# A change to a kernel

A Trainium2 kernel in Tile for eight cores. Each change is traced through the code before it is run; then its result is given, and at the end why.

## The inputs

From the reference program:

~~~python
kernel_name = 'mk_perceiver_d1_seqx_r4_5c6122'
~~~

The reference program's inputs, by name, type and shape, before any split over the cores:

~~~text
x: bfloat16 [8, 64, 256]
ctx_1024: bfloat16 [8, 1601, 256]
L0_xattn_Wq: bfloat16 [256, 256]
L0_xattn_bq: bfloat16 [256]
L0_xattn_Wk: bfloat16 [256, 256]
L0_xattn_bk: bfloat16 [256]
L0_xattn_Wv: bfloat16 [256, 256]
L0_xattn_bv: bfloat16 [256]
L0_xattn_Wo: bfloat16 [256, 256]
L0_xattn_bo: bfloat16 [256]
L0_attn_key: bfloat16 [4, 512, 256]
L0_attn_value: bfloat16 [4, 512, 256]
L0_attn_in_proj_weight: bfloat16 [768, 256]
L0_attn_out_proj_weight: bfloat16 [256, 256]
L0_ffn_Wg: bfloat16 [256, 8]
L0_ffn_bg: bfloat16 [8]
L0_ffn_W1: bfloat16 [8, 256, 1024]
L0_ffn_b1: bfloat16 [8, 1024]
L0_ffn_W2: bfloat16 [8, 1024, 256]
L0_ffn_b2: bfloat16 [8, 256]
~~~

## The kernel

This version passes the check below.

~~~python
from concourse import mybir
from concourse.libnrt import PhysicalAddress, get_dma_mask_from_physical, logical_to_physical_core_id
BF = mybir.dt.bfloat16
F32 = mybir.dt.float32
ACT = mybir.ActivationFunctionType
ALU = mybir.AluOpType
AX = mybir.AxisListType
NCH = 13
GROUPS = ([0], [1, 2, 3], [4], [5, 6], [7], [8], [9, 10], [11, 12])
VGROUPS = ([0], [1, 2], [3, 4], [5, 6], [7, 8], [9, 10], [11, 12])
def input_shard_spec():
    b = (("core_a", "core_b", "hbm"), None, None)
    return {"x": b, "ctx_1024": b}
def kernel(tc, ins, outs):
    nc = tc.nc
    out = outs[0]
    with (
        tc.sbuf_pool(name="const", bufs=1) as cp,
        tc.sbuf_pool(name="big", bufs=1) as bp,
        tc.sbuf_pool(name="work", bufs=3) as wp,
        tc.psum_pool(name="ps", bufs=1) as psum,
    ):
        body(tc, nc, ins, out, cp, bp, wp, psum)
def kp_of(ch):
    return 128 if ch < 12 else 65
def body(tc, nc, ins, out, cp, bp, wp, psum):
    V, S, P, T, D = nc.vector, nc.scalar, nc.gpsimd, nc.tensor, nc.sync
    order = tc.manual_schedule(engines={T.engine, V.engine, S.engine, P.engine})
    order.__enter__()
    wz = cp.tile([128, 128], BF, name="wz")
    V.memset(wz[:], 0.0)
    bqk = cp.tile([128, 2, 256], BF, name="bqk")
    V.memset(bqk[:], 0.0)
    ident = cp.tile([128, 128], BF, name="ident")
    V.memset(ident[:], 0.0)
    ones = cp.tile([128, 128], BF, name="ones")
    V.memset(ones[:], 1.0)
    bmask = cp.tile([128, 8, 64], BF, name="bmask")
    V.memset(bmask[:], 0.25)
    eps = cp.tile([128, 1], F32, name="eps")
    V.memset(eps[:], 1e-5)
    va, va_t = {}, {}
    for sub in VGROUPS:
        t = bp.tile([128, 2, 16, 17], BF, name=f"va{sub[0]}")
        V.memset(t[:, :, :, 16:17], 1.0)
        va_t[sub[0]] = t
        for i, ch in enumerate(sub):
            va[ch] = t[:, i]
    b2 = cp.tile([128, 256], BF, name="b2")
    V.memset(b2[:], 0.0)
    b1 = cp.tile([128, 8, 128], BF, name="b1")
    V.memset(b1[:], 0.0)
    def load_t(name, ap):
        t = bp.tile([128, 2, ap.shape[0]], BF, name=name)
        D.dma_start_transpose(out=t[:], in_=ap)
        return t
    x_sb = bp.tile([64, 256], BF, name="x_sb")
    D.dma_start(out=x_sb[:], in_=ins["x"][0])
    wk = bp.tile([128, 2, 256], BF, name="wk")
    P.dma_start(out=wk[:], in_=ins["L0_xattn_Wk"].rearrange("(c p) i -> p c i", p=128))
    wq = bp.tile([128, 2, 256], BF, name="wq")
    S.dma_start(out=wq[:], in_=ins["L0_xattn_Wq"].rearrange("(c p) i -> p c i", p=128))
    P.affine_select(out=ident[:], in_=ident[:], compare_op=ALU.not_equal, fill=1.0, base=0,
                    pattern=[[-1, 128]], channel_multiplier=1)
    P.dma_start(out=bqk[0:1, 0].rearrange("o (j a d) -> o j a d", a=2, d=16), in_=ins["L0_xattn_bq"].rearrange("(o a j d) -> o j a d", o=1, a=2, d=16))
    P.dma_start(out=bqk[0:1, 1].rearrange("o (j a d) -> o j a d", a=2, d=16), in_=ins["L0_xattn_bk"].rearrange("(o a j d) -> o j a d", o=1, a=2, d=16))
    bv = cp.tile([128, 256], BF, name="bv")
    P.dma_start(out=bv[:], in_=ins["L0_xattn_bv"].rearrange("(o d) -> o d", o=1).to_broadcast([128, 256]))
    S.preload_act_table_set("natural_log_exp_and_others")
    cin = ins["ctx_1024"][0]
    ctxT = {}
    lateT = {}
    ctxT[0] = load_t("ctxT0", cin[0:512])
    wvT = load_t("wvT", ins["L0_xattn_Wv"][:, :])
    ctxT[4] = load_t("ctxT4", cin[512:1024])
    ctxT[8] = bp.tile([128, 2, 592], BF, name="ctxT8")
    D.dma_start_transpose(out=ctxT[8][:, :, 0:576], in_=cin[1024:1600])
    with nc.allow_non_contiguous_dma(reason="the last key, transposed"):
        D.dma_start(out=ctxT[8][:, :, 576:577], in_=cin[1600:1601].rearrange("o (k p) -> p k o", p=128))
    w1, w2 = [], []
    def load_w1(e):
        a = bp.tile([128, 2, 1024], BF, name=f"w1_{e}")
        D.dma_start(out=a[:], in_=ins["L0_ffn_W1"][e].rearrange("(k p) h -> p k h", p=128))
        w1.append(a)
    def load_w2(e):
        a = bp.tile([128, 8, 256], BF, name=f"w2_{e}")
        D.dma_start(out=a[:], in_=ins["L0_ffn_W2"][e].rearrange("(j p) d -> p j d", p=128))
        w2.append(a)
    lateT["woT"] = load_t("woT", ins["L0_xattn_Wo"][:, :])
    load_w1(0)
    load_w2(0)
    wiT = load_t("wiT", ins["L0_attn_in_proj_weight"][:, :])
    load_w1(1)
    load_w2(1)
    lateT["wo2T"] = load_t("wo2T", ins["L0_attn_out_proj_weight"][:, :])
    for load in (load_w1, load_w2):
        for e in range(2, 8):
            load(e)
    P.affine_select(out=bmask[:], in_=bmask[:], compare_op=ALU.is_ge, fill=0.0, base=0,
                    pattern=[[-16, 8], [0, 64]], channel_multiplier=1)
    P.affine_select(out=bmask[:], in_=bmask[:], compare_op=ALU.is_ge, fill=0.0, base=15,
                    pattern=[[16, 8], [0, 64]], channel_multiplier=-1)
    rings = {"s": ["s0", "s1", "s2", "s3"], "m": ["m0", "m1", "m2"]}
    state = {"first": True, "safe": False}
    chk = cp.tile([128, 2, 8], F32, name="chk")
    def bank(dtype=F32, cols=512):
        tag = rings["m"].pop(0)
        rings["m"].append(tag)
        return psum.tile([128, cols], dtype, tag=tag, name="mbank")
    def copy(eng, o, i):
        if eng is S:
            S.activation(o, i, ACT.Copy)
        else:
            eng.tensor_copy(o, i)
    def transpose_w(src, name, engs):
        dst = bp.tile([128, 2, 256], BF, name=name)
        def part(k):
            ps = bank(BF, 256)
            for c in range(2):
                T.transpose(ps[:, c * 128:(c + 1) * 128], src[:, c, k * 128:(k + 1) * 128], ident[:])
            copy(engs[k], dst[:, k].rearrange("p (j a d) -> p a j d", a=2, d=16), ps[:].rearrange("p (a j d) -> p a j d", a=2, d=16))
        return dst, part
    def warm(n, dst=None):
        if state["safe"]:
            return
        if dst is None:
            ps = bank(F32, 128)
            for _ in range(n):
                T.matmul(ps[:], wz[:], wz[:], start=True, stop=True)
        else:
            for _ in range(n):
                T.matmul(dst[:, 0:128], wz[:], wz[:], start=False, stop=False, skip_group_check=True)
    def stats(xin):
        st = wp.tile([64, 6], F32, tag="st", name="st")
        V.bn_stats(st[:], xin)
        mv = wp.tile([64, 2], F32, tag="mv", name="mv")
        V.bn_aggr(mv[:], st[:])
        lv = wp.tile([64, 1], F32, tag="lv", name="lv")
        S.activation(lv[:], mv[:, 1:2], ACT.Ln, bias=eps[0:64])
        rs = wp.tile([64, 1], F32, tag="rs", name="rs")
        S.activation(rs[:], lv[:], ACT.Exp, scale=-0.5)
        xc = wp.tile([64, 256], BF, tag="xc", name="xc")
        V.tensor_scalar(xc[:], xin, mv[:, 0:1], None, op0=ALU.subtract)
        dg = wp.tile([64, 64], BF, tag="dg", name="dg")
        V.tensor_scalar(dg[:], ident[0:64, 0:64], rs[:], None, op0=ALU.mult)
        return xc, dg
    def xpose(xc_dg, name, dup=False, dst=None, split=False):
        xc, dg = xc_dg
        ps = bank(F32, 128)
        pv = ps[:].rearrange("p (k t) -> p k t", k=2)
        for k in range(2):
            T.matmul(pv[:, k], xc[:, k * 128:(k + 1) * 128], dg[:], start=True, stop=True)
        xT = bp.tile([128, 2, 64], BF, name=name)[:] if dst is None else dst
        if split:
            for k in range(2):
                V.tensor_copy(xT[:, k], pv[:, k])
        else:
            V.tensor_copy(xT, pv)
        if not dup:
            return xT
        xd = bp.tile([128, 2, 2, 64], BF, name=name + "d")
        S.activation(xd[:], pv.unsqueeze(2).to_broadcast([128, 2, 2, 64]), ACT.Copy)
        return xT, xd
    def attend_out(a, which, wT, X, before):
        V.reciprocal(chk[:, which], a[:, :, 0, 16])
        oz = []
        for i in range(2):
            o = wp.tile([128, 8, 16], BF, tag="oz", name="oz")
            V.tensor_tensor(o[:], a[:, :, i, 0:16], chk[:, which].unsqueeze(2).to_broadcast([128, 8, 16]), op=ALU.mult)
            oz.append(o)
        before()
        for i in range(2):
            ps = bank(F32, 64)
            T.matmul(ps[:], oz[i][:].rearrange("p j d -> p (j d)"), ident[:, 64 * i:64 * i + 64], start=True, stop=True)
            copy((S, V)[i], oT[i][:, 0:64], ps[:])
        if X is None:
            X = psum.tile([128, 512], F32, tag="acc", name="X")
            T.matmul(X[:, 256:512], i2[:], xbo[:], start=True, stop=False, skip_group_check=True)
        for i in range(2):
            T.matmul(X[:, 256:512], oT[i][:], wT[:, i], start=False, stop=False, skip_group_check=True)
        return X
    KT, KTg = {}, {}
    def keysT(ch, k, n):
        g = min(ch // 4 * 4, 8)
        return ctxT[g][:, k, (ch - g) * 128:(ch - g) * 128 + n]
    acc = psum.tile([128, 8, 2, 17], F32, tag="acc", name="acc")
    def next_s():
        tag = rings["s"].pop(0)
        rings["s"].append(tag)
        return psum.tile([128, 512], F32, tag=tag, name="s")
    bkf = cp.tile([128, 2], F32, name="bkf")
    def note(chs, c, t):
        KTg[chs[0], c] = t
        for i, ch in enumerate(chs):
            KT[ch, c] = t[:, 128 * i:128 * i + kp_of(ch)]
    def g_keys2(chs):
        n = sum(kp_of(ch) for ch in chs)
        ps = bank(F32, 2 * n)
        pv = ps[:].rearrange("p (c n) -> p c n", c=2)
        for c in range(2):
            for k in range(2):
                T.matmul(pv[:, c], wkT[:, k, c * 128:(c + 1) * 128], keysT(chs[0], k, n), start=(k == 0), stop=(k == 1))
        t = bp.tile([128, 2, n], BF, name=f"KT{chs[0]}")
        V.tensor_tensor(t[:], pv, bkf[:].unsqueeze(2).to_broadcast([128, 2, n]), op=ALU.add)
        for c in range(2):
            note(chs, c, t[:, c])
    def g_keys(chs, c, eng, ps=None, wait=False):
        n = sum(kp_of(c) for c in chs)
        ps = bank() if ps is None else ps
        for k in range(2):
            T.matmul(ps[:, 0:n], wkT[:, k, c * 128:(c + 1) * 128], keysT(chs[0], k, n), start=(k == 0), stop=(k == 1))
        t = bp.tile([128, n], BF, name=f"KT{chs[0]}_{c}")
        note(chs, c, t[:])
        def evacuate():
            if eng is S:
                S.activation(t[:], ps[:, 0:n], ACT.Identity, bias=bkf[:, c:c + 1])
            else:
                V.tensor_tensor(t[:], ps[:, 0:n], bkf[:, c:c + 1].to_broadcast([128, n]), op=ALU.add)
        if wait:
            return evacuate
        evacuate()
    def g_values(sub):
        ps = bank()
        pv = ps[:].rearrange("p (j h d) -> p j h d", j=2, d=16)
        for j, ch in enumerate(sub):
            for k in range(2):
                T.matmul(ps[0:kp_of(ch), j * 256:(j + 1) * 256], keysT(ch, k, kp_of(ch)), wvT[:, k], start=(k == 0), stop=(k == 1))
        for j, n in ((0, 1), (1, 1)) if sub[-1] == 12 else ((0, len(sub)),):
            kp = kp_of(sub[j])
            V.tensor_tensor(va_t[sub[0]][0:kp, j:j + n, :, 0:16], pv[0:kp, j:j + n],
                            bv[0:kp].rearrange("p (h d) -> p h d", d=16).unsqueeze(1).to_broadcast([kp, n, 16, 16]), op=ALU.add)
    def score(ch, c, dm=None):
        kp = kp_of(ch)
        ps = next_s()
        T.matmul(ps[0:kp], KT[ch, c], qblk[c][:].rearrange("p h q -> p (h q)"), start=True, stop=(dm is None))
        if dm is not None:
            T.matmul(ps[0:kp], ones[:, 0:kp], dm[:].rearrange("p g q -> p (g q)"), start=False, stop=True)
        pt = wp.tile([128, 512], BF, tag="pt", bufs=26, name="pt")
        S.activation(pt[0:kp], ps[0:kp], ACT.Exp)
        return pt
    def score_pair(ch):
        kp = kp_of(ch)
        ps = [next_s() for _ in range(2)]
        for c in range(2):
            for i in range(2):
                rows = slice(64 * i, 64 * i + 64)
                T.matmul(ps[i][0:kp, 256 * c:256 * c + 256], KT[ch, c][rows],
                         qblk[c][rows, 4 * i:4 * i + 4].rearrange("p h q -> p (h q)"), start=True, stop=True)
        pts = []
        for i in range(2):
            pt = wp.tile([128, 512], BF, tag="pt", bufs=26, name="pt")
            S.activation(pt[0:kp], ps[i][0:kp], ACT.Exp)
            pts.append(pt)
        return pts
    def pv_pair(acc, ch, pts):
        kp = kp_of(ch)
        for i in range(2):
            for c in range(2):
                for pp in range(2):
                    g = 4 * c + 2 * i + pp
                    T.matmul(acc[:, g].rearrange("p i e -> p (i e)"), pts[i][0:kp, 256 * c + 128 * pp:256 * c + 128 * pp + 128],
                             va[ch][0:kp].rearrange("p (i j) e -> p j i e", i=2)[:, g],
                             start=False, stop=(ch == 12), skip_group_check=True)
    def pv_acc(acc, ch, c, pt):
        kp = kp_of(ch)
        for pp in range(4):
            g = c * 4 + pp
            T.matmul(acc[:, g].rearrange("p i e -> p (i e)"), pt[0:kp, pp * 128:(pp + 1) * 128],
                     va[ch][0:kp].rearrange("p (i j) e -> p j i e", i=2)[:, g],
                     start=state["first"], stop=(ch == 12), skip_group_check=True)
            state["first"] = False
    G = GROUPS
    warm(25)
    seen = cp.tile([1, 2], BF, name="seen")
    V.tensor_copy(seen[:, 0:1], ident[0:1, 0:1])
    xn1 = stats(x_sb[:])
    rings["m"] += ["s3", "s2"]
    wqT, part_q = transpose_w(wq, "wqT", (S, V))
    wkT, part_k = transpose_w(wk, "wkT", (S, V))
    part_q(0)
    part_q(1)
    part_k(0)
    xn1T = xpose(xn1, "xn1T")
    part_k(1)
    rings["m"].remove("s3")
    rings["m"].remove("s2")
    psb = bank(F32, 2)
    for c in range(2):
        T.matmul(psb[:, c:c + 1], bqk[:, 1, c * 128:(c + 1) * 128], ones[:, 0:1], start=True, stop=True)
    S.activation(bkf[:], psb[:], ACT.Copy)
    psq = bank(F32, 128)
    pqv = psq[:].rearrange("p (c t) -> p c t", c=2)
    for c in range(2):
        T.matmul(pqv[:, c], bqk[:, 0, c * 128:(c + 1) * 128], ones[:, 0:64], start=True, stop=False)
        for k in range(2):
            T.matmul(pqv[:, c], wqT[:, k, c * 128:(c + 1) * 128], xn1T[:, k], start=False, stop=(k == 1))
    qT = bp.tile([128, 2, 64], BF, name="qT")
    V.tensor_copy(seen[:, 1:2], bmask[0:1, 0, 0:1])
    copy(V, qT[:], pqv)
    evac = [g_keys(G[0], c, S, next_s(), True) for c in range(2)]
    evac[0]()
    evac[1]()
    g_keys(G[1], 0, S, next_s())
    qblk = []
    for c in range(2):
        qb = bp.tile([128, 8, 64], BF, name=f"qblk{c}")
        V.tensor_tensor(qb[:], qT[:, c].unsqueeze(1).to_broadcast([128, 8, 64]), bmask[:], op=ALU.mult)
        qblk.append(qb)
    g_keys(G[1], 1, V, next_s())
    xbo = bp.tile([128, 256], BF, name="xbo")
    P.dma_start(out=xbo[0:64], in_=ins["x"][0])
    P.dma_start(out=xbo[64:128], in_=ins["L0_xattn_bo"].rearrange("(o d) -> o d", o=1).to_broadcast([64, 256]))
    wg = cp.tile([128, 2, 8], BF, name="wg")
    P.dma_start(out=wg[:], in_=ins["L0_ffn_Wg"].rearrange("(c p) e -> p c e", p=128))
    bg = cp.tile([128, 8], BF, name="bg")
    P.memset(bg[:], 0.0)
    P.dma_start(out=bg[0:1], in_=ins["L0_ffn_bg"].rearrange("(o d) -> o d", o=1))
    P.dma_start(out=b1[0:8], in_=ins["L0_ffn_b1"].rearrange("e (j p) -> j e p", p=128))
    P.dma_start(out=b2[0:8], in_=ins["L0_ffn_b2"][:, :])
    pmask = cp.tile([128, 2, 64], BF, name="pmask")
    P.tensor_tensor(pmask[:], bmask[:, 0:2], bmask[:, 2:4], op=ALU.add)
    P.tensor_tensor(pmask[:], pmask[:], bmask[:, 4:6], op=ALU.add)
    P.tensor_tensor(pmask[:], pmask[:], bmask[:, 6:8], op=ALU.add)
    i2 = cp.tile([128, 128], BF, name="i2")
    P.memset(i2[:, 64:128], 0.0)
    P.tensor_tensor(i2[:, 0:64], ident[:, 0:64], ident[:, 64:128], op=ALU.add)
    wiT2 = bp.tile([128, 2, 2, 256], BF, name="wiT2")
    cmask = cp.tile([64, 2, 64], BF, name="cmask")
    P.memset(cmask[:], 0.0)
    P.affine_select(out=cmask[:], in_=cmask[:], compare_op=ALU.is_ge, fill=-1e30, base=0,
                    pattern=[[0, 2], [1, 64]], channel_multiplier=-1)
    blk8 = cp.tile([128, 8, 64], BF, name="blk8")
    P.memset(blk8[:], 0.0)
    P.affine_select(out=blk8[:], in_=blk8[:], compare_op=ALU.not_equal, fill=1.0, base=0,
                    pattern=[[-1, 8], [0, 64]], channel_multiplier=1)
    sel8 = cp.tile([128, 8, 128], BF, name="sel8")
    P.memset(sel8[:], 0.0)
    P.affine_select(out=sel8[:], in_=sel8[:], compare_op=ALU.not_equal, fill=1.0, base=0,
                    pattern=[[-1, 8], [0, 128]], channel_multiplier=1)
    oT = []
    for i in range(2):
        oT.append(bp.tile([128, 128], BF, name=f"oT{i}"))
        P.memset(oT[i][:, 64:128], 0.0)
    hgs = []
    for i in range(8):
        hgs.append(bp.tile([128, 576], BF, name=f"hg{i}"))
        P.memset(hgs[i][:, 512:576], 0.0)
    yT = bp.tile([128, 192], BF, name="yT")
    P.memset(yT[:, 128:192], 0.0)
    xn3T = bp.tile([128, 192], BF, name="xn3T")
    P.memset(xn3T[:, 128:192], 0.0)
    gt = cp.tile([128, 128], BF, name="gt")
    P.memset(gt[:], 0.0)
    v2 = bp.tile([128, 2, 8, 17], BF, name="v2")
    P.memset(v2[:], 0.0)
    P.memset(v2[0:64, :, 0:4, 16:17], 1.0)
    P.memset(v2[64:128, :, 4:8, 16:17], 1.0)
    for i in range(2):
        for k in range(2):
            P.tensor_copy(wiT2[:, i, k].rearrange("p (j a d) -> p a j d", a=2, d=16),
                          wiT[:, k, 256 * i:256 * i + 256].rearrange("p (a j d) -> p a j d", a=2, d=16))
    pts = {}
    def K(*chs):
        return lambda: g_keys2(chs)
    def Vp(*sub):
        return lambda: g_values(sub)
    def PV(*chs):
        return lambda: [pv_pair(acc, ch, pts[ch]) for ch in chs]
    def PV0():
        for c, pt in first:
            pv_acc(acc, 0, c, pt)
    rings["s"].insert(0, "m2")
    rings["m"].remove("m2")
    first = [(0, score(0, 0))]
    g_values([0])
    first.append((1, score(0, 1)))
    g_keys2([4])
    for batch, work in (
        ([1, 2], [Vp(1, 2), K(5, 6), PV0]),
        ([3, 4], [K(7), Vp(3, 4), PV(1)]),
        ([5, 6], [K(8), K(9, 10), PV(2)]),
        ([7, 8], [Vp(5, 6), K(11, 12), PV(3)]),
        ([9, 10], [Vp(7, 8), Vp(9, 10), PV(4)]),
        ([11, 12], [PV(5), Vp(11, 12), PV(6, 7, 8, 9, 10, 11, 12)]),
    ):
        for ch in batch:
            pts[ch] = score_pair(ch)
        for f in work:
            f()
    rings["s"].remove("m2")
    rings["m"].append("m2")
    def masks():
        s2 = [next_s() for _ in range(4)]
        for c in range(2):
            for g in range(4):
                T.matmul(s2[g][64 * c:64 * c + 64, 0:128], ident[0:64, 0:64], cmask[:].rearrange("p h k -> p (h k)"),
                         start=True, stop=False, skip_group_check=True)
        return s2
    s2 = masks()
    X = attend_out(acc, 0, lateT["woT"], None, lambda: warm(5, s2[3][:, 256:384]))
    psc = bank(F32, 16)
    for e in range(6, 8):
        T.matmul(psc[:, 8 * e - 48:8 * e - 40], b1[:, e], ident[:, 0:8], start=True, stop=True)
    b1c = cp.tile([128, 2, 8], F32, name="b1c")
    S.activation(b1c[:].rearrange("p e j -> p (e j)"), psc[:], ACT.Copy)
    parts = (range(1, 4), range(4, 8))
    every = [bp.tile([64, len(part), 256], BF, name=f"every{part[0]}") for part in parts]
    for t in every:
        P.memset(t[:], 0.0)
    mine = bp.tile([64, 256], BF, name="mine")
    def rest(X, s2):
        warm(21, s2[3][:, 256:384])
        xn2T, xn2d = xpose(stats(X[0:64, 256:512]), "xn2T", True)
        warm(6, s2[3][:, 256:384])
        psq = bank(F32, 128)
        pq = psq[:].rearrange("p (c t) -> p c t", c=2)
        psk = bank(F32, 128)
        pk = psk[:].rearrange("p (c t) -> p c t", c=2)
        for i, o in enumerate((pq, pk)):
            for c in range(2):
                for k in range(2):
                    T.matmul(o[:, c], wiT2[:, i, k, c * 128:(c + 1) * 128], xn2T[:, k], start=(k == 0), stop=(k == 1))
        psv = bank(F32, 256)
        for k in range(2):
            T.matmul(psv[:], xn2d[:, k].rearrange("p i t -> p (i t)"), wiT[:, k, 512:768], start=(k == 0), stop=(k == 1))
        qb2 = wp.tile([128, 2, 2, 64], BF, name="qb2")
        V.tensor_tensor(qb2[:], pq.unsqueeze(2).to_broadcast([128, 2, 2, 64]), pmask[:].unsqueeze(1).to_broadcast([128, 2, 2, 64]), op=ALU.mult)
        kT2 = wp.tile([128, 2, 64], BF, name="kT2")
        S.activation(kT2[:], pk, ACT.Copy)
        if state["safe"]:
            nm = wp.tile([128, 8], F32, name="nm")
            for c in range(2):
                for g in range(4):
                    ps = bank(F32, 64)
                    T.matmul(ps[:], cmask[:].rearrange("p h q -> p (h q)"), ident[0:64, 0:64], start=True, stop=False)
                    T.matmul(ps[:], qb2[32 * g:32 * g + 32, c].rearrange("p a q -> p (a q)"), kT2[32 * g:32 * g + 32, c],
                             start=False, stop=True)
                    i = 4 * c + g
                    V.tensor_reduce(nm[:, i:i + 1], ps[:], axis=AX.X, op=ALU.max, negate=True)
                    dm = wp.tile([128, 128], BF, tag="dm2", name="dm2")
                    V.tensor_scalar(dm[:], ident[:], nm[:, i:i + 1], None, op0=ALU.mult)
                    T.matmul(s2[g][64 * c:64 * c + 64, 0:128], ones[:, 0:64], dm[:], start=False, stop=False, skip_group_check=True)
        for g in range(4):
            for c in range(2):
                T.matmul(s2[g][64 * c:64 * c + 64, 0:128], kT2[32 * g:32 * g + 32, c],
                         qb2[32 * g:32 * g + 32, c].rearrange("p a q -> p (a q)"), start=False, stop=True, skip_group_check=True)
        warm(6)
        pvv = psv[:].rearrange("p (a j d) -> p a j d", a=2, d=16)
        V.tensor_copy(v2[0:64, :, 0:4, 0:16], pvv[0:64, :, 0:4])
        V.tensor_copy(v2[64:128, :, 4:8, 0:16], pvv[64:128, :, 4:8])
        acc2 = bank(F32, 272)[:].rearrange("p (j a e) -> p j a e", a=2, e=17)
        for g in range(4):
            p2 = wp.tile([128, 128], BF, tag="p2", bufs=4, name="p2")
            S.activation(p2[:], s2[g][:, 0:128], ACT.Exp)
            for c in range(2):
                T.matmul(acc2[:, 4 * c + g].rearrange("p a e -> p (a e)"), p2[:], v2[:, :, 4 * c + g], start=True, stop=True)
        hbanks = {}
        def bias(e, ps):
            hbanks[e] = ps
            T.matmul(ps[:], b1[:, e], blk8[:].rearrange("p j t -> p (j t)"), start=True, stop=False, skip_group_check=True)
        def meanwhile():
            bias(0, next_s())
            bias(1, next_s())
            warm(3, hbanks[1])
        attend_out(acc2, 1, lateT["wo2T"], X, meanwhile)
        if not state["safe"]:
            good = wp.tile([128, 2, 2, 8], BF, name="good")
            P.tensor_scalar(good[:, 0], chk[:], 2.0 ** 60, None, op0=ALU.is_le)
            P.tensor_scalar(good[:, 1], chk[:], 2.0 ** -60, None, op0=ALU.is_ge)
            flag = cp.tile([1, 1], mybir.dt.int32, name="flag")
        bias(2, next_s())
        bias(3, next_s())
        bias(4, bank())
        bias(5, bank())
        held = rings["m"][1:]
        del rings["m"][1:]
        if not state["safe"]:
            psf = bank(F32, 32)
            T.matmul(psf[:], ones[:], good[:].rearrange("p a b h -> p (a b h)"), start=True, stop=True)
        warm(6, hbanks[5])
        st3 = stats(X[0:64, 256:512])
        if not state["safe"]:
            mn = wp.tile([1, 1], F32, name="mn")
            V.tensor_reduce(mn[:], psf[0:1], axis=AX.X, op=ALU.min)
            V.tensor_scalar(flag[:], mn[:], 127.5, None, op0=ALU.is_lt)
        x3 = xpose(st3, "x3", dst=xn3T[:, 0:128].rearrange("p (k t) -> p k t", k=2), split=True)
        def up(e, jk=[(j, k) for j in range(8) for k in range(2)]):
            biased = e in hbanks
            if not biased:
                hbanks[e] = next_s()
            ps = hbanks[e]
            for j, k in jk:
                T.matmul(ps[:, j * 64:(j + 1) * 64], w1[e][:, k, j * 128:(j + 1) * 128], x3[:, k],
                         start=(not biased and k == 0), stop=(k == 1), skip_group_check=True)
        def gelu(e):
            h = wp.tile([128, 8, 64], BF, tag="h", bufs=4, name="h")
            S.activation(h[:].rearrange("p j t -> p (j t)"), hbanks[e][:], ACT.Gelu)
            hg = hgs[e]
            V.tensor_tensor(hg[:, 0:512].rearrange("p (j t) -> p j t", j=8), h[:], gb[:, e].unsqueeze(1).to_broadcast([128, 8, 64]), op=ALU.mult)
            return hg
        def late_bias(e):
            hb = wp.tile([128, 8, 64], F32, tag="hb", bufs=2, name="hb")
            V.tensor_tensor(hb[:], hbanks[e][:].rearrange("p (j t) -> p j t", j=8), b1c[:, e - 6].unsqueeze(2).to_broadcast([128, 8, 64]), op=ALU.add)
            hbanks[e] = hb[:].rearrange("p j t -> p (j t)")
        def down(e, hg, n=8):
            for j in range(n):
                for c in range(2):
                    T.matmul(yps[c], w2[e][:, j, c * 128:(c + 1) * 128], hg[:, j * 64:(j + 1) * 64],
                             start=False, stop=(e == 7 and j == n - 1), skip_group_check=True)
        warm(5, hbanks[5])
        up(0, [(j, 0) for j in range(8)])
        psl = bank(F32, 8)
        T.matmul(psl[:], ones[:], bg[:], start=True, stop=False)
        for k in range(2):
            T.matmul(psl[:], xn3T[:, 64 * k:64 * k + 128], wg[:, k], start=False, stop=(k == 1))
        up(0, [(j, 1) for j in range(8)])
        up(1)
        m8 = wp.tile([64, 8], F32, name="m8")
        V.max(m8[:], psl[0:64])
        nm1 = wp.tile([64, 1], F32, name="nm1")
        V.tensor_scalar(nm1[:], m8[:, 0:1], -1.0, None, op0=ALU.mult)
        ex = wp.tile([64, 8], F32, name="ex")
        sm = wp.tile([64, 1], F32, name="sm")
        S.activation(ex[:], psl[0:64], ACT.Exp, bias=nm1[:], accum_out=sm[:])
        sel = wp.tile([64, 8], F32, name="sel")
        V.tensor_scalar(sel[:], psl[0:64], m8[:, 1:2], None, op0=ALU.is_ge)
        V.reciprocal(sm[:], sm[:])
        V.scalar_tensor_tensor(gt[0:64, 0:8], ex[:], sm[:], sel[:], op0=ALU.mult, op1=ALU.mult)
        up(2)
        psgt = bank(F32, 64)
        T.matmul(psgt[:], gt[:], ident[:, 0:64], start=True, stop=True)
        gT = wp.tile([128, 64], BF, name="gT")
        V.tensor_copy(gT[:], psgt[:])
        up(3)
        psg = bank(F32, 512)
        for e in range(8):
            T.matmul(psg[:, e * 64:(e + 1) * 64], sel8[:, e], gT[:], start=True, stop=True)
        gb = wp.tile([128, 8, 64], BF, name="gb")
        psgv = psg[:].rearrange("p (e t) -> p e t", e=8)
        V.tensor_copy(gb[:, 0:2], psgv[:, 0:2])
        up(4)
        up(5)
        hg = {0: gelu(0), 1: gelu(1)}
        yb = next_s()
        yps = [yb[:, 0:64], yb[:, 64:128]]
        for c in range(2):
            T.matmul(yps[c], b2[:, c * 128:(c + 1) * 128], gT[:], start=(c == 0), stop=False, skip_group_check=True)
        V.tensor_copy(gb[:, 2:8], psgv[:, 2:8])
        down(0, hg[0])
        down(1, hg[1])
        for e in range(2, 5):
            hg[e] = gelu(e)
        up(6)
        late_bias(6)
        hg[5] = gelu(5)
        down(2, hg[2])
        up(7)
        late_bias(7)
        for e in range(6, 8):
            hg[e] = gelu(e)
        for e in range(3, 7):
            down(e, hg[e])
        hg = hg[7]
        down(7, hg, 4)
        copy(S, yT[:, 0:128], yb[:, 0:128])
        for j in range(4, 8):
            T.matmul(X[:, 256:512], hg[:, j * 64:j * 64 + 128], w2[7][:, j], start=False, stop=False, skip_group_check=True)
        for c in range(2):
            T.matmul(X[:, 256 + c * 128:384 + c * 128], yT[:, 64 * c:64 * c + 128], ident[:], start=False, stop=(c == 1), skip_group_check=True)
        if not state["safe"]:
            state["unsafe"] = nc.values_load(flag[:], min_val=0, max_val=1)
        copy(S, mine[:], X[0:64, 256:512])
        rings["m"] += held
    rest(X, s2)
    order.__exit__(None, None, None)
    def cross_safe():
        dms = []
        for c in range(2):
            mx = wp.tile([128, 4, len(GROUPS)], F32, tag="mx", name="mx")
            for gi, chs in enumerate(GROUPS):
                n = sum(kp_of(ch) for ch in chs)
                for pp in range(4):
                    ps = bank()
                    T.matmul(ps[:, 0:n], qblk[c][:, 2 * pp:2 * pp + 2].rearrange("p h q -> p (h q)"), KTg[chs[0], c], start=True, stop=True)
                    V.tensor_reduce(mx[:, pp, gi:gi + 1], ps[:, 0:n], axis=AX.X, op=ALU.max)
            nm = wp.tile([128, 4], F32, tag="nmx", name="nmx")
            V.tensor_reduce(nm[:], mx[:], axis=AX.X, op=ALU.max, negate=True)
            dm = bp.tile([128, 4, 128], BF, name=f"dm{c}")
            for pp in range(4):
                V.tensor_scalar(dm[:, pp], ident[:], nm[:, pp:pp + 1], None, op0=ALU.mult)
            dms.append(dm)
        acc = psum.tile([128, 8, 2, 17], F32, tag="acc", name="acc3")
        state["first"] = True
        for ch in range(NCH):
            for c in range(2):
                pv_acc(acc, ch, c, score(ch, c, dms[c]))
        return attend_out(acc, 0, lateT["woT"], None, lambda: None)
    state["safe"] = True
    with tc.If(state["unsafe"], preferred_fallthrough_block=False):
        rest(cross_safe(), masks())
    with tc.collective(replica_groups=[list(range(8))], shared_outs=[t[:] for t in every], sems=2) as cc:
        for arm in tc.SwitchCoreId([P.engine]):
            first = arm.logical - arm.logical % 8
            chip = [PhysicalAddress.from_phys(logical_to_physical_core_id(first + k, arm.node_id_4), node_id=arm.node_id_4) for k in range(8)]
            masks = [get_dma_mask_from_physical(pa.phys, chip[0].phys) for pa in chip]
            rank = arm.logical % 8
            if rank == 0:
                cc.wait_entry_barrier(synchronizes=[t[:] for t in every])
            for part, t, recv in zip(parts, every, cc.sems):
                if rank == 0:
                    cc.wait_inc(recv, sum(masks[k].bit_count() for k in part), acquire=[t[:]])
                elif rank in part:
                    cc.remote_dma(t[:, rank - part[0]], mine[:], remote_sem=recv, pid=chip[0].pnc, routing_id=chip[0].rid, dma_engine_mask=masks[rank])
    D.dma_start(out=out[0], in_=mine[:])
    for part, t, eng in zip(parts, every, (P, D)):
        eng.dma_start(out=out[part[0]:part[-1] + 1].rearrange("r p f -> p r f"), in_=t[:])
~~~

## The check

Each version is built for the chip and then run in the instruction-level simulator with its race detector on. The run must end, and the outputs must be finite and agree with the reference within bounds. A version can fail by a data race, a semaphore race, a deadlock, NaN or inf, wrong values, a read of memory that it has not written, or a refusal by the build. The simulator fills memory that was never written with NaN and refuses most reads of bytes that still belong to an earlier tile. Tile gives a tile its slot at its first write; tiles of one tag take their slots in the order in which the code first writes them, while other ready work may be reordered; a deadlock over slots is found when the kernel is built.

## Change 1, to the kernel above

~~~diff
--- before.py
+++ after.py
@@ -130,15 +130,16 @@
         else:
             for _ in range(n):
                 T.matmul(dst[:, 0:128], wz[:], wz[:], start=False, stop=False, skip_group_check=True)
-    def stats(xin):
+    def stats(xin, mvp=None):
         st = wp.tile([64, 6], F32, tag="st", name="st")
         V.bn_stats(st[:], xin)
+        mvp = bank(F32, 4) if mvp is None else mvp
+        V.bn_aggr(mvp[0:64, 0:2], st[:])
         mv = wp.tile([64, 2], F32, tag="mv", name="mv")
         V.bn_aggr(mv[:], st[:])
-        lv = wp.tile([64, 1], F32, tag="lv", name="lv")
-        S.activation(lv[:], mv[:, 1:2], ACT.Ln, bias=eps[0:64])
+        S.activation(mvp[0:64, 2:3], mvp[0:64, 1:2], ACT.Ln, bias=eps[0:64])
         rs = wp.tile([64, 1], F32, tag="rs", name="rs")
-        S.activation(rs[:], lv[:], ACT.Exp, scale=-0.5)
+        S.activation(rs[:], mvp[0:64, 2:3], ACT.Exp, scale=-0.5)
         xc = wp.tile([64, 256], BF, tag="xc", name="xc")
         V.tensor_scalar(xc[:], xin, mv[:, 0:1], None, op0=ALU.subtract)
         dg = wp.tile([64, 64], BF, tag="dg", name="dg")
@@ -474,14 +475,14 @@
         bias(5, bank())
         held = rings["m"][1:]
         del rings["m"][1:]
+        psf = bank(F32, 64)
+        st3 = stats(X[0:64, 256:512], psf[:, 32:36])
         if not state["safe"]:
-            psf = bank(F32, 32)
-            T.matmul(psf[:], ones[:], good[:].rearrange("p a b h -> p (a b h)"), start=True, stop=True)
+            T.matmul(psf[:, 0:32], ones[:], good[:].rearrange("p a b h -> p (a b h)"), start=True, stop=True)
         warm(6, hbanks[5])
-        st3 = stats(X[0:64, 256:512])
         if not state["safe"]:
             mn = wp.tile([1, 1], F32, name="mn")
-            V.tensor_reduce(mn[:], psf[0:1], axis=AX.X, op=ALU.min)
+            V.tensor_reduce(mn[:], psf[0:1, 0:32], axis=AX.X, op=ALU.min)
             V.tensor_scalar(flag[:], mn[:], 127.5, None, op0=ALU.is_lt)
         x3 = xpose(st3, "x3", dst=xn3T[:, 0:128].rearrange("p (k t) -> p k t", k=2), split=True)
         def up(e, jk=[(j, k) for j in range(8) for k in range(2)]):
~~~

### Trace

1. Hunks in order.
 - `stats` gains `mvp=None`. When it is absent, `bank(F32, 4)` takes one more slot from the "m" ring. A second `V.bn_aggr` writes `mvp[0:64, 0:2]` in PSUM, the Ln result goes to `mvp[0:64, 2:3]`, and Exp reads that. `lv` disappears.
 - In `rest`, `psf = bank(F32, 64)` becomes unconditional and `st3` moves ahead of the flag matmul with `psf[:, 32:36]`. The matmul writes `psf[:, 0:32]`.
 - `tensor_reduce` reads `psf[0:1, 0:32]`.

2. Operand legality. `bn_aggr` is a Vector instruction with an SBUF input `st` and an fp32 PSUM output. Ln reads and writes PSUM on ScalarE with an SBUF bias of 64 partitions. Exp reads PSUM and writes SBUF. The Trainium skill's PSUM page allows VectorE and ScalarE 4-byte writes to PSUM, and all offsets (0, 4, 8 bytes, or 128, 132, 136) are multiples of 4. No GpSimd or DMA operand touches `mvp`. Legal.

3. Names and first reads. `mvp[.., 1:2]` is written by `bn_aggr` before Ln, and `2:3` by Ln before Exp. `mv[:, 0:1]` still has its own `bn_aggr` for `xc`. `lv` has no remaining reader. Column 3 is never read. Nothing unwritten is consumed, and the arithmetic is as before.

4. The extra `bank()` rotates the ring; does a tile now land on a live one? Startup: the ring is m0,m1,m2. `warm(25)` takes m0 and the first `mvp` takes m1, leaving m2,m0,m1, then s3,s2 are appended. part_q(0)=m2, part_q(1)=m0, part_k(0)=m1, `xpose`=s3, part_k(1)=s2. Only part_k(0) meets `mvp`, and waits for the S Exp. On S, Ln and Exp precede the part_q(0) copy; on V, `bn_aggr` precedes everything in the transposes. No instruction ahead of them waits on part_k(0). The s3 and s2 assignments are those the later `remove` calls expect, since five calls go once round.

5. Next: the ring is m2,m0,m1. `psb`=m2, `psq`=m0, leaving m1,m2,m0. Then `rings["s"].insert(0, "m2")` and the removal leave m1,m0. The first score takes m2 after `psb`, which `S.activation(bkf...)` has already read in S order. `g_values([0])`=m1 and `g_keys2([4])`=m0, whose earlier `psq` was read by `copy(V, qT[:], pqv)`. Eleven more K and Vp calls alternate, each evacuated on V in its own call. Thirteen calls leave m0,m1, and with m2 appended m0,m1,m2. The s ring makes 26 steps over five tags, ending s0..s3 after m2 is removed. Nothing there depends on which of m0 or m1 is first.

6. First `attend_out`: m0, m1. `psc`=m2. The ring is m0,m1,m2. In `rest`: `mvp`=m0 (the earlier tile there was read by the S copy that feeds `oT[0]`), `xpose`=m1, `psq`=m2, `psk`=m0 (after Exp), `psv`=m1 (after both `xpose` copies), `warm(6)`=m2 (after `qb2` reads `pq`), `acc2`=m0 (after `kT2` reads `pk`), `attend_out` m1 (after the `v2` copies) and m2. The ring is m0,m1,m2. Each of those readers stands in its engine's code before the instruction that needs the slot, so the manual order holds no cycle.

7. Is `held` still the pair of banks under bias 4 and 5? `bias(4)`=m0 (after `acc2` is normalised), `bias(5)`=m1, leaving m2,m0,m1. `held = rings["m"][1:]` is m0,m1, precisely those two. `psf` then takes m2, whose earlier tile is the second `attend_out` transpose, read by the V copy.

8. The shared `psf` bank. V `bn_aggr`, S Ln and S Exp act on columns 32 to 34; then T writes columns 0:32 of the same bank with `start=True`. Two questions arise. Does the start destroy the statistics? By the PSUM page, `first_mm` clears written bits and not data, and the statistics have been read by then in code order. Could T collide with S in the bank? The skill says two engines on one bank and quadrant raise a collision even at disjoint columns. Tile serialises any same-bank pair of two engines within one tensor, and `psf` is one tile, so the matmul waits for Exp. The V reduce after it is ordered by the true dependency.

9. Cycle search around that wait. T's `psf` matmul waits for Exp; Exp waits for Ln, then V `bn_aggr`, then `bn_stats` on X, then T's X matmuls, which stand earlier on T. It also waits for `good` on P, fed by `chk`. On V, `dg` waits for `rs`, then the reduce waits for the matmul; neither feeds Exp. The following `xpose` takes m2 again (the ring holds one tag) after the V reduce. `psl`, `psgt`, `psg` follow on m2. The added wait only stalls T.

10. The fallback body, built although data may skip it. The ring after `+= held` is m2,m0,m1. `cross_safe` makes 64 calls (64 mod 3 = 1): m0,m1,m2; `attend_out` takes m0,m1, leaving m2,m0,m1. `mvp`=m2, `xpose`=m0, `psq`=m1, `psk`=m2, `psv`=m0, leaving m1,m2,m0. The eight mask banks begin m1,m2,m0: the third wants m0 while `psv` is read only further down by the `v2` copies. Is that a deadlock? `order.__exit__` comes first, so the copies, which need only `psv` and older readers of `v2`, can run ahead of their code place. Without the change, the ring entering here is m0,m2,m1, and `psv` falls on m0 with banks m2,m1,m0 next: the same distance of three. The extra call has not shortened it.

11. Rest of the fallback: eight calls leave m0,m1,m2; `acc2`=m0, `attend_out` m1,m2, bias m0,m1, held m0,m1, `psf`=m2, first written by `bn_aggr`. No flag matmul exists there, and columns 0:32 are not read because the reduce is guarded. `xpose` follows on m2 once Exp is done.

12. Weighing. No stale read, ring clash or cycle was found. The riskiest new access is the matmul into `psf[:, 0:32]` beside the S operations on the same bank; it is closed by both lying in one tile, whose same-bank accesses Tile serialises. Remaining doubt lies with slot scheduling in the fallback body and an unseen builder rule for `bn_aggr` into PSUM. The forecast is a pass, with a slower tensor queue near the flag.

Verdict before the run: it passes the check (chance of passing: 84 in 100).

### Result

The version passed the check.

## Why change 1 passed

A near version deadlocked:

~~~text
concourse.bass_interp.DeadlockException: Deadlock detected!
Tile mbank_870 (needed by I-871, InstBNStatsAggregate from kernel.py::137) is waiting for a slot of tag 'm2' of pool 'ps' (bufs=1); all of that tag's slots are held by mbank_860.
If the tiles on a line above must be live at the same time, raise bufs= for their tag or give some of them another tag.
Core 0, ins I-873, InstBNStatsAggregate from kernel.py::139 deadlocked waiting for instruction I-871, InstBNStatsAggregate from kernel.py::137 to start in instruction I-873
[cut]
~~~

From that version to this one:

~~~diff
--- before.py
+++ after.py
@@ -131,8 +131,8 @@
             for _ in range(n):
                 T.matmul(dst[:, 0:128], wz[:], wz[:], start=False, stop=False, skip_group_check=True)
-    def stats(xin):
+    def stats(xin, mvp=None):
         st = wp.tile([64, 6], F32, tag="st", name="st")
         V.bn_stats(st[:], xin)
-        mvp = bank(F32, 4)
+        mvp = bank(F32, 4) if mvp is None else mvp
         V.bn_aggr(mvp[0:64, 0:2], st[:])
         mv = wp.tile([64, 2], F32, tag="mv", name="mv")
@@ -476,12 +476,12 @@
         held = rings["m"][1:]
         del rings["m"][1:]
+        psf = bank(F32, 64)
+        st3 = stats(X[0:64, 256:512], psf[:, 32:36])
         if not state["safe"]:
-            psf = bank(F32, 32)
-            T.matmul(psf[:], ones[:], good[:].rearrange("p a b h -> p (a b h)"), start=True, stop=True)
+            T.matmul(psf[:, 0:32], ones[:], good[:].rearrange("p a b h -> p (a b h)"), start=True, stop=True)
         warm(6, hbanks[5])
-        st3 = stats(X[0:64, 256:512])
         if not state["safe"]:
             mn = wp.tile([1, 1], F32, name="mn")
-            V.tensor_reduce(mn[:], psf[0:1], axis=AX.X, op=ALU.min)
+            V.tensor_reduce(mn[:], psf[0:1, 0:32], axis=AX.X, op=ALU.min)
             V.tensor_scalar(flag[:], mn[:], 127.5, None, op0=ALU.is_lt)
         x3 = xpose(st3, "x3", dst=xn3T[:, 0:128].rearrange("p (k t) -> p k t", k=2), split=True)
~~~

The weak spot is the third `stats` call. By then `del rings["m"][1:]` has left one "m" tag, which recounts to m2, with m0 and m1 held by bias banks 4 and 5.

In the near version `psf = bank(F32, 32)` took that tag, and `stats` then called `bank(F32, 4)` for the same one. `psf` is freed only after `V.tensor_reduce(mn[:], psf[0:1], ...)`, which stands after `stats` on V. V was still under `tc.manual_schedule`, so `bn_aggr` into `mvp` waited for a reduce queued behind it. The message matches: `mbank_870`, needed by I-871, waits for tag 'm2' held by `mbank_860`. The numbers fit `psf` at 860 if each tile and instruction takes one: the flag matmul is 861, the six matmuls of `warm(6, hbanks[5])` are 862 to 867, `st` is 868, `bn_stats` is 869 and `mvp` is 870. I-873, the second `bn_aggr`, waits behind I-871.

This version calls `stats(X[0:64, 256:512], psf[:, 32:36])`, so statistics and flag counts are one tile and no second slot is requested. Moving `stats` before the flag matmul is also sound: its chain needs only X and earlier V and S work, and the matmul waits for Exp because Tile orders same-bank accesses of two engines within one tensor.

The deciding rule, that a one-slot tag is reused only after its tile's last access (here a read), comes from the message and the code's order.

The trace in hindsight. The forecast was right. Step 7 (one tag left, `psf` on m2) with step 9 (nothing Exp needs waits for the flag matmul) decided it. 

Recounted: 13 calls on two tags, 26 scores on five, 64 calls in `cross_safe`, and step 10's unchanged ring m0,m2,m1 all agree with the code. Step 12 ranks the shared bank as the riskiest access; the near run shows the single remaining tag was the sharper one, and steps 7 to 9 close it.

The pass settles the two doubts of step 12 for the build: `bn_aggr` into PSUM was accepted, and the fallback body found slots. Step 10 rested partly on the scheduler moving the `v2` copies ahead. Whether the run entered the fallback is not shown, and chip behaviour is not run.

To carry over. When a helper under a manual engine order gains a PSUM tile, check each call for how many tags its ring still holds and whether the current holder's last reader stands later on the same engine. A slice of the holder's tile avoids the second slot, provided the accesses sharing that bank are ordered.
